# A change to a kernel

A Trainium2 kernel in raw Bass. Each change is traced through the code before it is run; then its result is given, and at the end why.

## The inputs

From the reference program:

~~~python
kernel_name = 'mk_xattn_ffn_d1_seqx_r4_cc21e9'
~~~

The reference program's inputs, by name, type and shape:

~~~text
x: float32 [32, 128, 1024]
ctx_4096: float32 [32, 128, 1024]
L0_xattn_Wq: float32 [128, 128]
L0_xattn_bq: float32 [128]
L0_xattn_Wk: float32 [128, 128]
L0_xattn_bk: float32 [128]
L0_xattn_Wv: float32 [128, 128]
L0_xattn_bv: float32 [128]
L0_xattn_Wo: float32 [128, 128]
L0_xattn_bo: float32 [128]
L0_ffn_gate_w: float32 [8, 1024]
L0_ffn_lora_A: float32 [8, 64, 1024]
L0_ffn_lora_B: float32 [8, 1024, 64]
~~~

## The kernel

This version passes the check below. Parts that the changes do not touch are left out, as marked.

~~~python
from contextlib import ExitStack
import numpy as np
import concourse.bass as bass
from concourse import mybir
F32 = mybir.dt.float32
F32R = mybir.dt.float32r
BF16 = mybir.dt.bfloat16
U32 = mybir.dt.uint32
ALU = mybir.AluOpType
ACT = mybir.ActivationFunctionType
AX_X = mybir.AxisListType.X
P = 128
T = 1024
BATCHES = 32
HEADS = 8
HD = P // HEADS
WINDOW = 16
PAD_LEFT = WINDOW // 2
QT = 16
KT = 32
TILES = T // QT
# ... lines 22 to 27 stand in the diff
PW = P // PAIRS
EXPERTS = 8
RANK = 64
ER = EXPERTS * RANK
FK = T // P
EK = ER // P
HALF = T // 2
ER2 = ER // 2
DW = ER + EXPERTS
D1 = ER2 + EXPERTS
EPS = 1e-5
SCALE = HD ** -0.5
MASKED = -1e30
# ... lines 41 to 43 left out
    def count(self, per, k):
        fixed = per * self.c + k
        return fixed if isinstance(self.j, int) and self.j == 0 else self.j * (2 * per) + fixed
# ... lines 47 to 54 left out
def build(nc, x, ctx, wqkvo, biases, down_w, up_w, ident_in, masks_in, consts_in, out):
    with ExitStack() as stack:
        def sb(name, shape, dt=F32):
            return stack.enter_context(nc.sbuf_tensor(name, shape, dt))
# ... lines 59 to 62 left out
        w_split = sb("w_split", [P, 2, 4 * P], F32R)
        down_split = sb("down_split", [P, 2, FK * DW], F32R)
        up_split = sb("up_split", [P, 2, EK * T], F32R)
        ident = sb("ident", [P, P])
        mask_rows = sb("mask_rows", [P, P], BF16)
        mask_cols = sb("mask_cols", [P, CW], BF16)
# ... lines 69 to 76 stand in the diff
        resid = [resid_pair[:, n * T:(n + 1) * T] for n in range(2)]
# ... lines 78 to 88 stand in the diff
        row_sum = sb("row_sum", [P, TILES])
        row_inv = sb("row_inv", [P, TILES])
        stats = sb("stats", [P, 2, 2, 6])
        moments = sb("moments", [P, 2, 2])
        var_eps = sb("var_eps", [P, 2])
        rstd = sb("rstd", [P, 2])
        shift = sb("shift", [P, 2])
        logits = sb("logits", [P, EXPERTS])
# ... lines 97 to 102 left out
        bank_a = psum("bank_a", T)
        bank_b = [psum(f"bank_b{m}", CW) for m in range(CHUNKS)]
        bank_c = psum("bank_c", T)
        small_in = sem("small_in")
        weights_in = [sem(f"weights_in{n}") for n in range(5)]
        weights_hi, weights_lo = sem("weights_hi"), sem("weights_lo")
        masks_ready, bq_ready = sem("masks_ready"), sem("bq_ready")
        pads_zero = sem("pads_zero")
        q_diag_zero, v_diag_zero = sem("q_diag_zero"), sem("v_diag_zero")
        raw_in = sem("raw_in")
        resid_in = [sem("resid_in0"), sem("resid_in1")]
        stored = [sem("stored0"), sem("stored1")]
        q_placed, v_placed = sem("q_placed"), sem("v_placed")
        q_done, k_done, v_done = sem("q_done"), sem("k_done"), sem("v_done")
        down_done, pv_done, ht_done = sem("down_done"), sem("pv_done"), sem("ht_done")
        scores_done, o_done = sem("scores_done"), sem("o_done")
        up_done, xt_done = sem("up_done"), sem("xt_done")
        q_out, k_out, v_out = sem("q_out"), sem("k_out"), sem("v_out")
        gap_exp, even_out, ht_hi = sem("gap_exp"), sem("even_out"), sem("ht_hi")
        exp_done, xt_hi = sem("exp_done"), sem("xt_hi")
        v_t_done, gate_step, h_done = sem("v_t_done"), sem("gate_step"), sem("h_done")
        attn_done, attn_hi = sem("attn_done"), sem("attn_hi")
        ln1_step, xn_done, xn_hi = sem("ln1_step"), sem("xn_done"), sem("xn_hi")
        ht_lo, max_done, shifted = sem("ht_lo"), sem("max_done"), sem("shifted")
        sum_done, inv_done, prob_t_done = sem("sum_done"), sem("inv_done"), sem("prob_t_done")
        x1_done, ln2_step, xn2_done = sem("x1_done"), sem("ln2_step"), sem("xn2_done")
        ctx_hi, result_done, xt_lo = sem("ctx_hi"), sem("result_done"), sem("xt_lo")
        attn_lo, rstd1, xn_lo = sem("attn_lo"), sem("rstd1"), sem("xn_lo")
        prob_done, rstd2, ctx_lo = sem("prob_done"), sem("rstd2"), sem("ctx_lo")
# ... lines 132 to 147 left out
                    step(*(Batch(j, first + u + d) for d in (1, 0, -1, -2)))
            for i in range(first + 2 * loops, BATCHES + 2):
                step(*(Batch(0, i + d) if 0 <= i + d < BATCHES else None for d in (1, 0, -1, -2)))
        @block.sync
        def _(sp):
# ... lines 153 to 158 stand in the diff
                sp.dma_start(bias[:], biases).then_inc(small_in, 16)
                sp.dma_start(prob[:, 0:P + CW], masks_in).then_inc(small_in, 16)
                sp.dma_start(ident[:], ident_in).then_inc(small_in, 16)
            def step(ahead, cur, prev, old):
                ahead_row, prev_row, old_row = (b and b.row(sp) for b in (ahead, prev, old))
                if ahead:
                    if ahead.c >= 1:
                        sp.wait_ge(ctx_lo, ahead.count(1, 0))
                    sp.dma_start(raw[:], x[ahead_row]).then_inc(raw_in, 16)
                    if ahead.c == 0:
                        constants()
                if prev:
                    if prev.c >= 2:
                        sp.wait_ge(stored[prev.parity], prev.turn(0))
# ... lines 173 to 178 stand in the diff
                    if ahead.c == 0:
                        load_piece(1)
                        load_piece(2)
                        load_piece(3)
                    if ahead.c == 1:
                        sp.wait_ge(weights_lo, 3)
                        load_piece(4)
                if cur:
                    if cur.c >= 1:
# ... lines 188 to 207 stand in the diff
            steps(sp, step)
            sp.wait_ge(stored[0], 16 * (BATCHES // 2))
            sp.wait_ge(stored[1], 16 * (BATCHES // 2))
        @block.tensor
        def _(pe):
            pe.wait_ge(weights_lo, 1)
# ... lines 214 to 219 left out
            def product(*operands):
                for n in range(3):
                    last = one_pass(n, *operands)
                return last
            def project_pass(n, bank, which, source):
# ... lines 225 to 353 stand in the diff
            def split_hi(n):
                _, exact, parts = pieces[n]
                act.wait_ge(weights_in[n], 16)
                nc.scalar.activation(parts[:, 0, :], exact, ACT.Copy).then_inc(weights_hi, 1)
            split_hi(0)
            act.wait_ge(small_in, 16 * 4)
            nc.scalar.activation(mask_rows[:], prob[:, 0:P], ACT.Copy).then_inc(masks_ready, 1)
# ... lines 361 to 428 stand in the diff
        @block.vector
        def _(dve):
            def split_lo(n):
                _, exact, parts = pieces[n]
                dve.wait_ge(weights_hi, n + 1)
                nc.vector.tensor_tensor(parts[:, 1, :], exact, parts[:, 0, :].bitcast(F32),
                                        ALU.subtract).then_inc(weights_lo, 1)
# ... lines 436 to 439 left out
            def layernorm_stats(which, source, semaphore, batch):
# ... lines 441 to 448 left out
                nc.vector.tensor_scalar(var_eps[:, which:which + 1], moments[:, which, 1:2], EPS, None,
                                        ALU.add).then_inc(semaphore, 1)
            def layernorm_shift(which, semaphore, batch):
                nc.vector.scalar_tensor_tensor(shift[:, which:which + 1], moments[:, which, 0:1], -1.0,
                                               rstd[:, which:which + 1], ALU.mult,
                                               ALU.mult).then_inc(semaphore, 1)
# ... lines 455 to 467 stand in the diff
                dve.wait_ge(gate_step, old.count(13, 3))
                fence(gate_step, 2)
                nc.vector.max_index(top_at[:], top[:], logits[:]).then_inc(gate_step, 1)
                dve.wait_ge(gate_step, old.count(13, 5))
                nc.vector.tensor_copy(top_atf[:], top_at[:, 0:2]).then_inc(gate_step, 1)
# ... lines 473 to 486 left out
                nc.vector.tensor_tensor(pick[:, 2, :], pick[:, 0, :], pick[:, 1, :],
                                        ALU.add).then_inc(gate_step, 1)
                dve.wait_ge(gate_step, old.count(13, 13))
            def weigh_experts(old, n):
                experts = slice(n * EXPERTS // 2, (n + 1) * EXPERTS // 2)
                dve.wait_ge(down_done, old.count(2, n + 1))
                if n == 0 and old.c >= 1:
# ... lines 494 to 505 stand in the diff
                if m >= 2 or cur.c >= 1:
                    dve.wait_ge(prob_t_done, cur.count(CHUNKS, m - 1))
                nc.vector.tensor_tensor(prob[:, m % 2 * CW:(m % 2 + 1) * CW].rearrange("p (n j) -> p n j", j=KT), scores,
                                        row_max[:, cols].unsqueeze(2).broadcast_to([P, CT, KT]),
                                        ALU.subtract).then_inc(shifted, 1)
            def weights_sum(cur, m):
                cols = slice(m * CT, (m + 1) * CT)
                dve.wait_ge(exp_done, cur.count(CHUNKS, m + 1))
                nc.vector.tensor_reduce(row_sum[:, cols],
                                        prob[:, m % 2 * CW:(m % 2 + 1) * CW].rearrange("p (n j) -> p n j", j=KT),
                                        AX_X, ALU.add).then_inc(sum_done, 1)
                dve.wait_ge(sum_done, cur.count(CHUNKS, m + 1))
                if m == 0 and cur.c >= 1:
                    dve.wait_ge(prob_done, cur.count(CHUNKS, 0))
# ... lines 520 to 527 stand in the diff
                y = resid[old.parity][:, n * HALF:(n + 1) * HALF]
                dve.wait_ge(up_done, old.count(2, n + 1))
# ... lines 530 to 552 stand in the diff
                    nc.vector.tensor_scalar(raw[:], raw[:], rstd[:, 0:1], shift[:, 0:1], ALU.mult,
# ... lines 554 to 586 stand in the diff
                    for n in range(2):
                        half = slice(n * HALF, (n + 1) * HALF)
                        dve.wait_ge(o_done, prev.count(2, n + 1))
                        nc.vector.scalar_tensor_tensor(x1[:, half], bank_c[:, half], bias[:, 3:4],
                                                       x1[:, half], ALU.add,
                                                       ALU.add).then_inc(x1_done, 1)
# ... lines 593 to 634 stand in the diff
            for padded in (k_sb, v_sb):
                nc.gpsimd.memset(padded[:, 0:PAD_LEFT], 0.0).then_inc(pads_zero, 1)
                nc.gpsimd.memset(padded[:, PAD_LEFT + T:KPAD], 0.0).then_inc(pads_zero, 1)
            nc.gpsimd.memset(q_diag[:], 0.0).then_inc(q_diag_zero, 1)
            pool.wait_ge(small_in, 16 * 4)
            def weights_norm(cur, m):
                cols = slice(m * CT, (m + 1) * CT)
                pool.wait_ge(inv_done, cur.count(CHUNKS, m + 1))
                p3 = prob[:, m % 2 * CW:(m % 2 + 1) * CW].rearrange("p (n j) -> p n j", j=KT)
                nc.gpsimd.tensor_tensor(p3, p3, row_inv[:, cols].unsqueeze(2).broadcast_to([P, CT, KT]),
                                        ALU.mult).then_inc(prob_done, 1)
            def step(ahead, cur, prev, old):
                if ahead:
                    pool.wait_ge(ln1_step, ahead.count(6, 5))
                    nc.gpsimd.tensor_tensor(rstd[:, 0:1], var_eps[:, 0:1], consts[:, 2:3],
                                            ALU.pow).then_inc(rstd1, 1)
# ... lines 651 to 668 stand in the diff
                                            ALU.subtract).then_inc(ctx_lo, 1)
                    if ahead.c == 0:
                        pool.wait_ge(weights_lo, 4)
# ... lines 672 to 677 stand in the diff
    rows = np.arange(P)
    mask_rows = (rows[:, None] == rows[None, :] % QT).astype(np.float32)
    key = np.arange(CW) % KT
    inside = (key[None, :] >= rows[:, None]) & (key[None, :] < rows[:, None] + WINDOW)
    mask_cols = np.where(inside | (rows[:, None] >= QT), 0.0, MASKED).astype(np.float32)
    consts = np.zeros((P, 4 + EXPERTS), np.float32)
# ... lines 684 to 688 left out
    return np.eye(P, dtype=np.float32), np.concatenate([mask_rows, mask_cols], axis=1), consts
def kernel(**inputs):
# ... lines 691 to 698 left out
    down = a["L0_ffn_lora_A"].reshape(ER, T)
    down = np.concatenate([down[:ER2], a["L0_ffn_gate_w"], down[ER2:]], axis=0)
    down = down.T.reshape(FK, P, DW).transpose(1, 0, 2).reshape(P, FK * DW)
    up = a["L0_ffn_lora_B"].transpose(0, 2, 1).reshape(EK, P, T).transpose(1, 0, 2).reshape(P, EK * T)
    ident, masks, consts = shape_constants()
# ... lines 704 to 715 left out
~~~

## The check

Each version is built for the chip and then run in the instruction-level simulator with its race detector on. The run must end, and the outputs must be finite and agree with the reference within bounds. A version can fail by a data race, a semaphore race, a deadlock, NaN or inf, wrong values, a read of memory that it has not written, or a refusal by the build. The simulator fills memory that was never written with NaN and refuses most reads of bytes that still belong to an earlier tile.

## Change 1, to the kernel above

~~~diff
--- before.py
+++ after.py
@@ -22,6 +22,7 @@
 CHUNKS = 4
 CT = TILES // CHUNKS
 CW = CT * KT
+HT = TILES // 2
 GROUPS = 4
 KPAD = T + 2 * PAD_LEFT
 PAIRS = 4
@@ -69,8 +70,8 @@
         bias = sb("bias", [P, 4])
         bq_scaled = sb("bq_scaled", [P, 1])
         consts = sb("consts", [P, 4 + EXPERTS])
-        q_diag = sb("q_diag", [P, HEADS * T])
-        v_diag = sb("v_diag", [P, PAIRS // 2 * PW * TILES])
+        q_diag = sb("q_diag", [P, HEADS * QT * HT])
+        v_diag = sb("v_diag", [P, PAIRS * PW * HT])
         raw = sb("raw", [P, T])
         src_split = sb("src_split", [P, 2, T], F32R)
         resid_pair = sb("resid_pair", [P, 2 * T])
@@ -78,11 +79,13 @@
         q_sb = sb("q_sb", [P, T])
         k_sb = sb("k_sb", [P, KPAD])
         v_sb = sb("v_sb", [P, KPAD])
-        v_t = sb("v_t", [P, PW * TILES])
+        v_t = sb("v_t", [P, 2, PW * HT])
         prob = sb("prob", [P, 2 * CW])
         prob_t = sb("prob_t", [P, TILES * KT])
         attn = sb("attn", [P, T])
-        mid_split = sb("mid_split", [P, 2, T], F32R)
+        xn2 = sb("xn2", [P, T])
+        attn_split = sb("attn_split", [P, 2, T], F32R)
+        xt_split = sb("xt_split", [P, 2, T], F32R)
         h_sb = sb("h_sb", [P, ER])
         ht_split = sb("ht_split", [P, 2, ER], F32R)
         row_max = sb("row_max", [P, TILES])
@@ -153,6 +156,18 @@
             def load_piece(n):
                 source, buffer, _ = pieces[n]
                 sp.dma_start(buffer, source).then_inc(weights_in[n], 16)
+            def place_q(half):
+                w = QT * HT
+                for h in range(HEADS):
+                    rows = slice(HD * h, HD * (h + 1))
+                    sp.dma_start(q_diag[rows, h * w:(h + 1) * w],
+                                 q_sb[rows, half * w:(half + 1) * w]).then_inc(q_placed, 16)
+            def place_v(half):
+                w = PW * HT
+                for g in range(PAIRS):
+                    rows = slice(PW * g, PW * (g + 1))
+                    sp.dma_start(v_diag[rows, g * w:(g + 1) * w],
+                                 v_t[rows, half, :]).then_inc(v_placed, 16)
             def constants():
                 load_piece(0)
                 sp.dma_start(consts[:], consts_in).then_inc(small_in, 16)
@@ -173,6 +188,9 @@
                     if prev.c <= 1:
                         sp.wait_ge(weights_lo, 5)
                     sp.dma_start(resid[prev.parity], x[prev_row]).then_inc(resid_in[prev.parity], 16)
+                if cur:
+                    sp.wait_ge(scores_done, cur.count(CHUNKS, 2))
+                    place_q(1)
                 if ahead:
                     sp.wait_ge(xn_lo, ahead.count(1, 1))
                     sp.dma_start(raw[:], ctx[ahead_row]).then_inc(raw_in, 16)
@@ -188,20 +206,19 @@
                         sp.wait_ge(pv_done, cur.count(CHUNKS, 0))
                     else:
                         sp.wait_ge(v_diag_zero, 1)
-                    sp.wait_ge(v_t_done, cur.count(1, 1))
-                    for g in range(PAIRS):
-                        at = g % 2 * PW * TILES
-                        sp.dma_start(v_diag[PW * g:PW * (g + 1), at:at + PW * TILES],
-                                     v_t[PW * g:PW * (g + 1), :]).then_inc(v_placed, 16)
+                    sp.wait_ge(v_t_done, cur.count(CHUNKS, 2))
+                    place_v(0)
                 if ahead:
                     if ahead.c >= 1:
                         sp.wait_ge(scores_done, ahead.count(CHUNKS, 0))
                     else:
                         sp.wait_ge(q_diag_zero, 1)
                     sp.wait_ge(q_out, ahead.count(1, 1))
-                    for h in range(HEADS):
-                        sp.dma_start(q_diag[HD * h:HD * (h + 1), h * T:(h + 1) * T],
-                                     q_sb[HD * h:HD * (h + 1), :]).then_inc(q_placed, 16)
+                    place_q(0)
+                if cur:
+                    sp.wait_ge(pv_done, cur.count(CHUNKS, 2))
+                    sp.wait_ge(v_t_done, cur.count(CHUNKS, 4))
+                    place_v(1)
                 if old:
                     sp.wait_ge(result_done, old.count(2, 2))
                     sp.dma_start(out[old_row], resid[old.parity]).then_inc(stored[old.parity], 16)
@@ -225,129 +242,148 @@
                 half = slice(n // 3 * HALF, (n // 3 + 1) * HALF)
                 return one_pass(n % 3, bank[:, half], w_split, slice(which * P, (which + 1) * P),
                                 source, half, True, True)
+            def tiles(m, s):
+                return [(t, m % 2 * CT + t) for t in range(s * CT // GROUPS, (s + 1) * CT // GROUPS)]
+            def open_scores(cur, m):
+                if m >= 2 or cur.c >= 1:
+                    pe.wait_ge(shifted, cur.count(CHUNKS, m - 1))
+                nc.tensor.matmul(bank_b[m % 2][:], mask_rows[:], mask_cols[:],
+                                 start=True, stop=False, skip_group_check=True)
+            def scores_group(m, s):
+                for t, n in tiles(m, s):
+                    at = (m * CT + t) * QT
+                    last = nc.tensor.matmul(bank_b[m % 2][:, t * KT:(t + 1) * KT],
+                                            q_diag[:, n:n + (P - 1) * HT + 1:HT],
+                                            k_sb[:, at:at + KT],
+                                            start=False, stop=t == CT - 1, skip_group_check=True)
+                if s == GROUPS - 1:
+                    last.then_inc(scores_done, 1)
+            def weighted_group(m, s):
+                for t, n in tiles(m, s):
+                    at = (m * CT + t) * KT
+                    last = nc.tensor.matmul(bank_b[2 + m % 2][:, t * PW:(t + 1) * PW],
+                                            v_diag[:, n:n + (P - 1) * HT + 1:HT],
+                                            prob_t[:, at:at + KT], start=True, stop=True)
+                if s == GROUPS - 1:
+                    last.then_inc(pv_done, 1)
+            def transposes(bank, source, blocks):
+                for f in blocks:
+                    last = nc.tensor.transpose(bank[:, f * P:(f + 1) * P],
+                                               source[:, f * P:(f + 1) * P], ident[:])
+                return last
+            def down(n, f):
+                lo, hi = ((0, D1), (D1, DW))[n]
+                last = product(bank_a[:, n * HALF:n * HALF + hi - lo], xt_split,
+                               slice(f * P, (f + 1) * P), down_split,
+                               slice(f * DW + lo, f * DW + hi), f == 0, f == FK - 1)
+                if f == FK - 1:
+                    last.then_inc(down_done, 1)
+            def up(n, e):
+                last = product(bank_a[:, n * HALF:(n + 1) * HALF], ht_split,
+                               slice(e * P, (e + 1) * P), up_split,
+                               slice(e * T + n * HALF, e * T + (n + 1) * HALF),
+                               e == 0, e == EK - 1)
+                if e == EK - 1:
+                    last.then_inc(up_done, 1)
             def step(ahead, cur, prev, old):
-                if cur:
-                    pe.wait_ge(ctx_hi, cur.count(1, 1))
-                    pe.wait_ge(ctx_lo, cur.count(1, 1))
-                    if cur.c >= 2:
-                        pe.wait_ge(x1_done, cur.count(2, -2))
-                    pe.wait_ge(q_out, cur.count(1, 1))
-                    for n in range(6):
-                        last = project_pass(n, bank_c, 2, src_split)
-                    last.then_inc(v_done, 1)
-                    for n in range(6):
-                        if n % 3 == 0 and cur.c >= 3:
-                            pe.wait_ge(result_done, cur.count(2, n // 3 - 5))
-                        last = project_pass(n, bank_a, 1, src_split)
-                    last.then_inc(k_done, 1)
+                if old:
+                    pe.wait_ge(xn2_done, old.count(1, 1))
+                    if old.c >= 1:
+                        pe.wait_ge(result_done, old.count(2, 0))
+                    transposes(bank_a, xn2, range(0, 4)).then_inc(xt_done, 1)
+                    transposes(bank_a, xn2, range(4, FK)).then_inc(xt_done, 1)
+                if cur:
+                    pe.wait_ge(k_out, cur.count(1, 1))
+                    for n in range(3):
+                        project_pass(n, bank_c, 2, src_split)
+                    pe.wait_ge(q_placed, cur.count(32 * HEADS, 16 * HEADS))
+                    for m in range(2):
+                        open_scores(cur, m)
+                        for s in range(GROUPS):
+                            scores_group(m, s)
+                            if m == 0 and s < 3:
+                                last = project_pass(3 + s, bank_c, 2, src_split)
+                                if s == 2:
+                                    last.then_inc(v_done, 1)
+                if prev:
+                    pe.wait_ge(v_placed, prev.count(32 * PAIRS, 32 * PAIRS))
                 if old:
                     pe.wait_ge(xt_hi, old.count(2, 2))
                     pe.wait_ge(xt_lo, old.count(2, 2))
-                    if prev:
-                        pe.wait_ge(shifted, prev.count(CHUNKS, CHUNKS))
-                if prev:
-                    pe.wait_ge(v_placed, prev.count(16 * PAIRS, 16 * PAIRS))
-                for m in range(CHUNKS):
+                    if old.c == 0:
+                        pe.wait_ge(weights_lo, 5)
+                for m in range(2, CHUNKS):
                     if prev:
                         pe.wait_ge(prob_t_done, prev.count(CHUNKS, m + 1))
-                        if m >= 2:
-                            pe.wait_ge(attn_done, prev.count(CHUNKS, m - 1))
-                        elif prev.c >= 1:
-                            pe.wait_ge(xt_lo, prev.count(2, m - 1))
+                        pe.wait_ge(attn_done, prev.count(CHUNKS, m - 1))
                     for s in range(GROUPS):
+                        if prev:
+                            weighted_group(m, s)
                         if old:
-                            if m == s == old.c == 0:
-                                pe.wait_ge(weights_lo, 5)
-                            n, f = divmod(m * GROUPS + s, FK)
-                            lo, hi = ((0, D1), (D1, DW))[n]
-                            last = product(bank_b[2 + n][:, 0:hi - lo], mid_split,
-                                           slice(f * P, (f + 1) * P), down_split,
-                                           slice(f * DW + lo, f * DW + hi), f == 0, f == FK - 1)
-                            if f == FK - 1:
-                                last.then_inc(down_done, 1)
-                        if prev:
-                            for t in range(s * CT // GROUPS, (s + 1) * CT // GROUPS):
-                                n = m * CT + t
-                                for rows in (slice(0, P // 2), slice(P // 2, P)):
-                                    last = nc.tensor.matmul(
-                                        bank_b[m % 2][rows, t * PW:(t + 1) * PW],
-                                        v_diag[rows, n:n + (P // 2 - 1) * TILES + 1:TILES],
-                                        prob_t[rows, n * KT:(n + 1) * KT], start=True, stop=True)
-                            if s == GROUPS - 1:
-                                last.then_inc(pv_done, 1)
-                if ahead:
-                    pe.wait_ge(xn_hi, ahead.count(1, 1))
-                    pe.wait_ge(xn_lo, ahead.count(1, 1))
-                    if cur:
-                        pe.wait_ge(v_out, cur.count(1, 1))
-                if cur:
-                    pe.wait_ge(q_placed, cur.count(16 * HEADS, 16 * HEADS))
-                    pe.wait_ge(k_out, cur.count(1, 1))
-                for m in range(CHUNKS):
-                    if m == 1 and old:
-                        pe.wait_ge(h_done, old.count(2, 2))
-                        if cur:
-                            pe.wait_ge(k_out, cur.count(1, 1))
-                        else:
-                            pe.wait_ge(result_done, old.count(2, 0))
-                        for e in range(EK):
-                            last = nc.tensor.transpose(bank_a[:, e * P:(e + 1) * P],
-                                                       h_sb[:, e * P:(e + 1) * P], ident[:])
-                        last.then_inc(ht_done, 1)
-                    if m == 1 and prev:
-                        pe.wait_ge(attn_hi, prev.count(1, 1))
-                        pe.wait_ge(attn_lo, prev.count(1, 1))
-                    if m == 2 and old:
-                        pe.wait_ge(ht_hi, old.count(1, 1))
-                        pe.wait_ge(ht_lo, old.count(1, 1))
-                    if cur:
-                        if m >= 2 and old:
-                            pe.wait_ge(h_done, old.count(2, m - 1))
-                        if m < 2 and cur.c >= 1:
-                            pe.wait_ge(attn_done, cur.count(CHUNKS, m - 1))
-                        nc.tensor.matmul(bank_b[m][:], mask_rows[:], mask_cols[:],
-                                         start=True, stop=False, skip_group_check=True)
-                    for s in range(GROUPS):
-                        if cur:
-                            for t in range(s * CT // GROUPS, (s + 1) * CT // GROUPS):
-                                n = m * CT + t
-                                last = nc.tensor.matmul(
-                                    bank_b[m][:, t * KT:(t + 1) * KT],
-                                    q_diag[:, n:n + (P - 1) * TILES + 1:TILES],
-                                    k_sb[:, n * QT:n * QT + KT],
-                                    start=False, stop=t == CT - 1, skip_group_check=True)
-                            if s == GROUPS - 1:
-                                last.then_inc(scores_done, 1)
-                        if m == 3 and s == 1 and prev:
-                            pe.wait_ge(xn2_done, prev.count(1, 1))
-                            if cur:
-                                pe.wait_ge(shifted, cur.count(CHUNKS, 2))
-                            for f in range(FK):
-                                last = nc.tensor.transpose(bank_b[f // 4][:, f % 4 * P:(f % 4 + 1) * P],
-                                                           attn[:, f * P:(f + 1) * P], ident[:])
-                                if f % 4 == 3:
-                                    last.then_inc(xt_done, 1)
-                        passes = ((0, 1), (2,), (3, 4), (5,))[s]
-                        if m == 0 and ahead:
-                            for n in passes:
+                            down(0, (m - 2) * GROUPS + s)
+                        if m == 3 and ahead:
+                            if s == 0:
+                                pe.wait_ge(xn_hi, ahead.count(1, 1))
+                                pe.wait_ge(xn_lo, ahead.count(1, 1))
+                                if cur:
+                                    pe.wait_ge(v_out, cur.count(1, 1))
+                            for n in ((0, 1), (2,), (3, 4), (5,))[s]:
                                 last = project_pass(n, bank_c, 0, src_split)
                             if s == GROUPS - 1:
                                 last.then_inc(q_done, 1)
-                        if m == 1 and prev:
-                            if s == 0 and ahead:
-                                pe.wait_ge(q_out, ahead.count(1, 1))
-                            for n in passes:
-                                last = project_pass(n, bank_c, 3, mid_split)
+                if cur:
+                    pe.wait_ge(q_placed, cur.count(32 * HEADS, 32 * HEADS))
+                for m in range(2, CHUNKS):
+                    if cur:
+                        open_scores(cur, m)
+                    for s in range(GROUPS):
+                        if cur:
+                            scores_group(m, s)
+                        if m == 2 and old:
+                            down(1, 2 * s)
+                            down(1, 2 * s + 1)
+                        if m == 3 and prev:
+                            if s == 0:
+                                pe.wait_ge(attn_hi, prev.count(1, 1))
+                                pe.wait_ge(attn_lo, prev.count(1, 1))
+                                if ahead:
+                                    pe.wait_ge(q_out, ahead.count(1, 1))
+                                elif cur:
+                                    pe.wait_ge(v_out, cur.count(1, 1))
+                            for n in ((0, 1), (2,), (3, 4), (5,))[s]:
+                                last = project_pass(n, bank_c, 3, attn_split)
                                 if n % 3 == 2:
                                     last.then_inc(o_done, 1)
-                        if m >= 2 and old:
-                            n, e = m - 2, s
-                            last = product(bank_a[:, n * HALF:(n + 1) * HALF], ht_split,
-                                           slice(e * P, (e + 1) * P), up_split,
-                                           slice(e * T + n * HALF, e * T + (n + 1) * HALF),
-                                           e == 0, e == EK - 1)
-                            if e == EK - 1:
-                                last.then_inc(up_done, 1)
+                        if m == 3 and s == 2 and old:
+                            pe.wait_ge(h_done, old.count(2, 2))
+                            transposes(bank_a, h_sb, range(EK)).then_inc(ht_done, 1)
+                if cur:
+                    pe.wait_ge(v_placed, cur.count(32 * PAIRS, 16 * PAIRS))
+                if old:
+                    pe.wait_ge(ht_hi, old.count(1, 1))
+                    pe.wait_ge(ht_lo, old.count(1, 1))
+                for m in range(2):
+                    if cur:
+                        pe.wait_ge(prob_t_done, cur.count(CHUNKS, m + 1))
+                        if cur.c >= 1:
+                            pe.wait_ge(attn_done, cur.count(CHUNKS, m - 1))
+                    for s in range(GROUPS):
+                        if cur:
+                            weighted_group(m, s)
+                        if old:
+                            up(m, s)
+                        if m == 1 and s < 3 and ahead:
+                            if s == 0:
+                                pe.wait_ge(ctx_hi, ahead.count(1, 1))
+                                pe.wait_ge(ctx_lo, ahead.count(1, 1))
+                                if prev:
+                                    pe.wait_ge(x1_done, prev.count(2, 2))
+                                else:
+                                    pe.wait_ge(q_out, ahead.count(1, 1))
+                            project_pass(2 * s, bank_c, 1, src_split)
+                            last = project_pass(2 * s + 1, bank_c, 1, src_split)
+                            if s == 2:
+                                last.then_inc(k_done, 1)
             steps(pe, step)
         @block.scalar
         def _(act):
@@ -361,68 +397,73 @@
             nc.scalar.activation(mask_cols[:], prob[:, P:P + CW], ACT.Copy).then_inc(masks_ready, 1)
             nc.scalar.activation(bq_scaled[:], bias[:, 0:1], ACT.Copy, scale=SCALE).then_inc(bq_ready, 1)
             act.wait_ge(pads_zero, 4)
-            def even_heads(prev, m):
-                act.wait_ge(pv_done, prev.count(CHUNKS, m + 1))
-                if m == 0 and prev.c >= 1:
-                    act.wait_ge(xt_done, prev.count(2, 0))
-                src = bank_b[m % 2][:].rearrange("p (n h i) -> p n h i", h=2, i=QT)
+            def even_heads(b, m):
+                act.wait_ge(pv_done, b.count(CHUNKS, m + 1))
+                if m == 0 and b.c >= 1:
+                    act.wait_ge(attn_lo, b.count(1, 0))
+                src = bank_b[2 + m % 2][:].rearrange("p (n h i) -> p n h i", h=2, i=QT)
                 dst = attn[:, m * CT * QT:(m + 1) * CT * QT]
                 nc.scalar.activation(dst.rearrange("p (n i) -> p n i", i=QT), src[:, :, 0, :],
                                      ACT.Copy, scale=consts[:, 0:1]).then_inc(even_out, 1)
             def exponentials(cur, m):
                 act.wait_ge(shifted, cur.count(CHUNKS, m + 1))
-                nc.scalar.activation(prob[:, m % 2 * CW:(m % 2 + 1) * CW], prob[:, m % 2 * CW:(m % 2 + 1) * CW], ACT.Exp).then_inc(exp_done, 1)
+                half = slice(m % 2 * CW, (m % 2 + 1) * CW)
+                nc.scalar.activation(prob[:, half], prob[:, half], ACT.Exp).then_inc(exp_done, 1)
             def step(ahead, cur, prev, old):
+                if old:
+                    for n in range(2):
+                        act.wait_ge(xt_done, old.count(2, n + 1))
+                        if n == 0 and old.c >= 1:
+                            act.wait_ge(down_done, old.count(2, 0))
+                        half = slice(n * HALF, (n + 1) * HALF)
+                        nc.scalar.activation(xt_split[:, 0, half], bank_a[:, half],
+                                             ACT.Copy).then_inc(xt_hi, 1)
                 if cur:
                     act.wait_ge(v_done, cur.count(1, 1))
                     if cur.c >= 1:
-                        act.wait_ge(v_t_done, cur.count(1, 0))
+                        act.wait_ge(v_t_done, cur.count(CHUNKS, 0))
                     nc.scalar.activation(v_sb[:, PAD_LEFT:PAD_LEFT + T], bank_c[:], ACT.Identity,
                                          bias=bias[:, 2:3]).then_inc(v_out, 1)
-                    act.wait_ge(k_done, cur.count(1, 1))
-                    if cur.c >= 1:
-                        act.wait_ge(scores_done, cur.count(CHUNKS, 0))
-                    nc.scalar.activation(k_sb[:, PAD_LEFT:PAD_LEFT + T], bank_a[:], ACT.Identity,
-                                         bias=bias[:, 1:2]).then_inc(k_out, 1)
                     if cur.c == 0:
                         split_hi(1)
                         split_hi(2)
                         split_hi(3)
-                if prev:
-                    even_heads(prev, 0)
-                    even_heads(prev, 1)
+                    exponentials(cur, 0)
+                    exponentials(cur, 1)
+                if prev:
+                    even_heads(prev, 2)
+                if ahead:
+                    act.wait_ge(q_done, ahead.count(1, 1))
+                    if ahead.c >= 1:
+                        act.wait_ge(q_placed, ahead.count(32 * HEADS, 0))
+                    else:
+                        act.wait_ge(bq_ready, 1)
+                    nc.scalar.activation(q_sb[:].rearrange("p (h i n) -> p h n i", h=2, n=HT),
+                                         bank_c[:].rearrange("p (h n i) -> p h n i", h=2, i=QT),
+                                         ACT.Identity, bias=bq_scaled[:], scale=SCALE).then_inc(q_out, 1)
+                if prev:
+                    even_heads(prev, 3)
                 if old:
                     act.wait_ge(gate_step, old.count(13, 7))
                     nc.scalar.activation(gate[:, 1:2], gate[:, 0:1], ACT.Exp).then_inc(gap_exp, 1)
-                if prev:
-                    even_heads(prev, 2)
-                    even_heads(prev, 3)
-                if ahead:
-                    act.wait_ge(q_done, ahead.count(1, 1))
-                    if ahead.c >= 1:
-                        act.wait_ge(q_placed, ahead.count(16 * HEADS, 0))
-                    else:
-                        act.wait_ge(bq_ready, 1)
-                    nc.scalar.activation(q_sb[:].rearrange("p (i n) -> p n i", n=TILES),
-                                         bank_c[:].rearrange("p (n i) -> p n i", i=QT), ACT.Identity,
-                                         bias=bq_scaled[:], scale=SCALE).then_inc(q_out, 1)
-                if cur:
-                    exponentials(cur, 0)
+                if cur:
+                    exponentials(cur, 2)
                 if old:
                     act.wait_ge(ht_done, old.count(1, 1))
                     if old.c >= 1:
                         act.wait_ge(up_done, old.count(2, 0))
                     nc.scalar.activation(ht_split[:, 0, :], bank_a[:, 0:ER], ACT.Copy).then_inc(ht_hi, 1)
                 if cur:
-                    exponentials(cur, 1)
-                    exponentials(cur, 2)
-                if prev:
-                    for n in range(2):
-                        act.wait_ge(xt_done, prev.count(2, n + 1))
-                        nc.scalar.activation(mid_split[:, 0, n * HALF:(n + 1) * HALF], bank_b[n][:],
-                                             ACT.Copy).then_inc(xt_hi, 1)
-                if cur:
                     exponentials(cur, 3)
+                    even_heads(cur, 0)
+                if ahead:
+                    act.wait_ge(k_done, ahead.count(1, 1))
+                    if ahead.c >= 1:
+                        act.wait_ge(scores_done, ahead.count(CHUNKS, 0))
+                    nc.scalar.activation(k_sb[:, PAD_LEFT:PAD_LEFT + T], bank_c[:], ACT.Identity,
+                                         bias=bias[:, 1:2]).then_inc(k_out, 1)
+                if cur:
+                    even_heads(cur, 1)
                     if cur.c == 0:
                         split_hi(4)
             steps(act, step)
@@ -455,13 +496,13 @@
                 dve.wait_ge(semaphore, batch.count(6, 6))
             def join_heads(prev, m):
                 dve.wait_ge(even_out, prev.count(CHUNKS, m + 1))
-                src = bank_b[m % 2][:].rearrange("p (n h i) -> p n h i", h=2, i=QT)
+                src = bank_b[2 + m % 2][:].rearrange("p (n h i) -> p n h i", h=2, i=QT)
                 dst = attn[:, m * CT * QT:(m + 1) * CT * QT].rearrange("p (n i) -> p n i", i=QT)
                 nc.vector.scalar_tensor_tensor(dst, src[:, :, 1, :], consts[:, 1:2], dst,
                                                ALU.mult, ALU.add).then_inc(attn_done, 1)
             def choose_experts(old):
                 dve.wait_ge(down_done, old.count(2, 1))
-                nc.vector.tensor_copy(logits[:], bank_b[2][:, ER2:D1]).then_inc(gate_step, 1)
+                nc.vector.tensor_copy(logits[:], bank_a[:, ER2:D1]).then_inc(gate_step, 1)
                 dve.wait_ge(gate_step, old.count(13, 1))
                 fence(gate_step, 2)
                 nc.vector.max(top[:], logits[:]).then_inc(gate_step, 1)
@@ -494,12 +535,12 @@
                     dve.wait_ge(ht_done, old.count(1, 0))
                 nc.vector.tensor_tensor(
                     h_sb[:, n * ER2:(n + 1) * ER2].rearrange("p (e r) -> p e r", r=RANK),
-                    bank_b[2 + n][:, 0:ER2].rearrange("p (e r) -> p e r", r=RANK),
+                    bank_a[:, n * HALF:n * HALF + ER2].rearrange("p (e r) -> p e r", r=RANK),
                     pick[:, 2, experts].unsqueeze(2).broadcast_to([P, EXPERTS // 2, RANK]),
                     ALU.mult).then_inc(h_done, 1)
             def scores_shift(cur, m):
                 cols = slice(m * CT, (m + 1) * CT)
-                scores = bank_b[m][:].rearrange("p (n j) -> p n j", j=KT)
+                scores = bank_b[m % 2][:].rearrange("p (n j) -> p n j", j=KT)
                 dve.wait_ge(scores_done, cur.count(CHUNKS, m + 1))
                 nc.vector.tensor_reduce(row_max[:, cols], scores, AX_X, ALU.max).then_inc(max_done, 1)
                 dve.wait_ge(max_done, cur.count(CHUNKS, m + 1))
@@ -520,8 +561,8 @@
                 nc.vector.reciprocal(row_inv[:, cols], row_sum[:, cols]).then_inc(inv_done, 1)
             def weights_transpose(cur, m):
                 dve.wait_ge(prob_done, cur.count(CHUNKS, m + 1))
-                if m == 0 and cur.c >= 1:
-                    dve.wait_ge(pv_done, cur.count(CHUNKS, 0))
+                if cur.c >= 1:
+                    dve.wait_ge(pv_done, cur.count(CHUNKS, m - 3))
                 nc.vector.transpose(prob_t[:, m * CW:(m + 1) * CW],
                                     prob[:, m % 2 * CW:(m % 2 + 1) * CW]).then_inc(prob_t_done, 1)
             def add_mixture(old, n):
@@ -530,23 +571,18 @@
                 nc.vector.tensor_tensor(y, bank_a[:, n * HALF:(n + 1) * HALF], y,
                                         ALU.add).then_inc(result_done, 1)
             def step(ahead, cur, prev, old):
-                if cur:
-                    dve.wait_ge(v_out, cur.count(1, 1))
-                    if cur.c >= 1:
-                        dve.wait_ge(v_placed, cur.count(16 * PAIRS, 0))
-                    windows = bass.AP(tensor=v_sb[:].tensor, offset=0,
-                                      ap=[[KPAD, P], [QT, TILES], [1, KT]])
-                    nc.vector.transpose(v_t[:].rearrange("p (c n) -> p n c", n=TILES),
-                                        windows).then_inc(v_t_done, 1)
-                    if cur.c == 0:
-                        split_lo(1)
-                        split_lo(2)
-                        split_lo(3)
+                if old:
+                    for n in range(2):
+                        half = slice(n * HALF, (n + 1) * HALF)
+                        dve.wait_ge(xt_hi, old.count(2, n + 1))
+                        nc.vector.tensor_tensor(xt_split[:, 1, half], bank_a[:, half],
+                                                xt_split[:, 0, half].bitcast(F32),
+                                                ALU.subtract).then_inc(xt_lo, 1)
                 if ahead:
                     dve.wait_ge(raw_in, ahead.count(32, 16))
                     layernorm_stats(0, raw, ln1_step, ahead)
-                if prev:
-                    join_heads(prev, 0)
+                if cur:
+                    scores_shift(cur, 0)
                 if ahead:
                     dve.wait_ge(rstd1, ahead.count(1, 1))
                     layernorm_shift(0, ln1_step, ahead)
@@ -554,33 +590,55 @@
                                             ALU.add).then_inc(xn_done, 1)
                     dve.wait_ge(xn_done, ahead.count(1, 1))
                     if cur:
-                        dve.wait_ge(k_done, cur.count(1, 1))
+                        dve.wait_ge(v_done, cur.count(1, 1))
                     nc.vector.tensor_copy(src_split[:, 0, :], raw[:]).then_inc(xn_hi, 1)
-                if prev:
-                    join_heads(prev, 1)
+                if cur:
+                    for h in range(2):
+                        dve.wait_ge(v_out, cur.count(1, 1))
+                        if cur.c >= 1:
+                            dve.wait_ge(v_placed, cur.count(32 * PAIRS, 16 * PAIRS * (h - 1)))
+                        windows = bass.AP(tensor=v_sb[:].tensor, offset=h * HT * QT,
+                                          ap=[[KPAD, P], [QT, HT], [1, KT]])
+                        nc.vector.transpose(v_t[:, h, :].rearrange("p (c n) -> p n c", n=HT),
+                                            windows).then_inc(v_t_done, 2)
+                    if cur.c == 0:
+                        split_lo(1)
+                        split_lo(2)
+                        split_lo(3)
+                    weights_sum(cur, 0)
+                    scores_shift(cur, 1)
+                if prev:
+                    join_heads(prev, 2)
+                if cur:
+                    weights_transpose(cur, 0)
+                    weights_sum(cur, 1)
+                if prev:
+                    join_heads(prev, 3)
+                    dve.wait_ge(attn_done, prev.count(CHUNKS, CHUNKS))
+                    if prev.c >= 1:
+                        dve.wait_ge(o_done, prev.count(2, 0))
+                    nc.vector.tensor_copy(attn_split[:, 0, :], attn[:]).then_inc(attn_hi, 1)
                 if old:
                     choose_experts(old)
                     weigh_experts(old, 0)
-                if prev:
-                    join_heads(prev, 2)
-                    join_heads(prev, 3)
+                if cur:
+                    weights_transpose(cur, 1)
+                if ahead:
+                    dve.wait_ge(raw_in, ahead.count(32, 32))
+                    dve.wait_ge(q_done, ahead.count(1, 1))
+                    nc.vector.tensor_copy(src_split[:, 0, :], raw[:]).then_inc(ctx_hi, 1)
                 if old:
                     weigh_experts(old, 1)
-                if prev:
-                    dve.wait_ge(attn_done, prev.count(CHUNKS, CHUNKS))
-                    if old:
-                        dve.wait_ge(down_done, old.count(2, 2))
-                    nc.vector.tensor_copy(mid_split[:, 0, :], attn[:]).then_inc(attn_hi, 1)
-                if cur:
-                    scores_shift(cur, 0)
+                if cur:
+                    scores_shift(cur, 2)
+                    weights_sum(cur, 2)
                 if old:
                     dve.wait_ge(ht_hi, old.count(1, 1))
                     nc.vector.tensor_tensor(ht_split[:, 1, :], bank_a[:, 0:ER],
                                             ht_split[:, 0, :].bitcast(F32),
                                             ALU.subtract).then_inc(ht_lo, 1)
                 if cur:
-                    weights_sum(cur, 0)
-                    scores_shift(cur, 1)
+                    scores_shift(cur, 3)
                 if prev:
                     x1 = resid[prev.parity]
                     dve.wait_ge(resid_in[prev.parity], prev.turn(1))
@@ -593,42 +651,25 @@
                     dve.wait_ge(x1_done, prev.count(2, 2))
                     layernorm_stats(1, x1, ln2_step, prev)
                 if cur:
-                    weights_transpose(cur, 0)
+                    weights_transpose(cur, 2)
+                    weights_sum(cur, 3)
+                    join_heads(cur, 0)
                 if prev:
                     dve.wait_ge(rstd2, prev.count(1, 1))
                     layernorm_shift(1, ln2_step, prev)
-                    dve.wait_ge(attn_lo, prev.count(1, 1))
-                    nc.vector.tensor_scalar(attn[:], x1[:], rstd[:, 1:2], shift[:, 1:2], ALU.mult,
+                    if prev.c >= 1:
+                        dve.wait_ge(xt_done, prev.count(2, 0))
+                    nc.vector.tensor_scalar(xn2[:], x1[:], rstd[:, 1:2], shift[:, 1:2], ALU.mult,
                                             ALU.add).then_inc(xn2_done, 1)
-                if cur:
-                    weights_sum(cur, 1)
-                if ahead:
-                    dve.wait_ge(raw_in, ahead.count(32, 32))
-                    dve.wait_ge(q_done, ahead.count(1, 1))
-                    nc.vector.tensor_copy(src_split[:, 0, :], raw[:]).then_inc(ctx_hi, 1)
-                if cur:
-                    weights_transpose(cur, 1)
-                    scores_shift(cur, 2)
-                    weights_sum(cur, 2)
-                if prev:
-                    for n in range(2):
-                        half = slice(n * HALF, (n + 1) * HALF)
-                        dve.wait_ge(xt_hi, prev.count(2, n + 1))
-                        nc.vector.tensor_tensor(mid_split[:, 1, half], bank_b[n][:],
-                                                mid_split[:, 0, half].bitcast(F32),
-                                                ALU.subtract).then_inc(xt_lo, 1)
                 if old:
                     add_mixture(old, 0)
                 if cur:
-                    scores_shift(cur, 3)
+                    weights_transpose(cur, 3)
+                    join_heads(cur, 1)
                 if old:
                     add_mixture(old, 1)
-                if cur:
-                    weights_sum(cur, 3)
-                    weights_transpose(cur, 2)
-                    weights_transpose(cur, 3)
-                    if cur.c == 0:
-                        split_lo(4)
+                if cur and cur.c == 0:
+                    split_lo(4)
             steps(dve, step)
         @block.gpsimd
         def _(pool):
@@ -651,18 +692,13 @@
                     pool.wait_ge(xn_hi, ahead.count(1, 1))
                     nc.gpsimd.tensor_tensor(src_split[:, 1, :], raw[:], src_split[:, 0, :].bitcast(F32),
                                             ALU.subtract).then_inc(xn_lo, 1)
+                if cur:
+                    weights_norm(cur, 0)
+                    weights_norm(cur, 1)
                 if prev:
                     pool.wait_ge(attn_hi, prev.count(1, 1))
-                    nc.gpsimd.tensor_tensor(mid_split[:, 1, :], attn[:], mid_split[:, 0, :].bitcast(F32),
+                    nc.gpsimd.tensor_tensor(attn_split[:, 1, :], attn[:], attn_split[:, 0, :].bitcast(F32),
                                             ALU.subtract).then_inc(attn_lo, 1)
-                if cur:
-                    weights_norm(cur, 0)
-                if prev:
-                    pool.wait_ge(ln2_step, prev.count(6, 5))
-                    nc.gpsimd.tensor_tensor(rstd[:, 1:2], var_eps[:, 1:2], consts[:, 2:3],
-                                            ALU.pow).then_inc(rstd2, 1)
-                if cur:
-                    weights_norm(cur, 1)
                 if ahead:
                     pool.wait_ge(ctx_hi, ahead.count(1, 1))
                     nc.gpsimd.tensor_tensor(src_split[:, 1, :], raw[:], src_split[:, 0, :].bitcast(F32),
@@ -672,6 +708,11 @@
                         nc.gpsimd.memset(v_diag[:], 0.0).then_inc(v_diag_zero, 1)
                 if cur:
                     weights_norm(cur, 2)
+                if prev:
+                    pool.wait_ge(ln2_step, prev.count(6, 5))
+                    nc.gpsimd.tensor_tensor(rstd[:, 1:2], var_eps[:, 1:2], consts[:, 2:3],
+                                            ALU.pow).then_inc(rstd2, 1)
+                if cur:
                     weights_norm(cur, 3)
             steps(pool, step)
 def shape_constants():
~~~

### Trace

1. Hunks in order.
- Constants: adds `HT = 32`.
- Buffers: `q_diag` goes from 8192 to 4096 columns, and `v_diag` stays 4096. `v_t` becomes `[P, 2, 1024]`. `mid_split` becomes `attn_split` plus `xt_split`, and `xn2` is new.
- SP helpers: `place_q(half)` and `place_v(half)`, incrementing `q_placed` and `v_placed`.
- SP step: half 1 of q after `scores_done` 2, half 0 of v after `v_t_done` 2, half 0 of q, then half 1 of v after `pv_done` 2.
- PE: whole step reordered. Scores use `bank_b[m % 2]`, weighted values `bank_b[2 + m % 2]`, down, up and transposes `bank_a`, and all projections `bank_c`.
- ACT: reordered. `k_out` reads `bank_c`, `xt_hi` reads `bank_a`, and q gets a half-major layout.
- DVE: `join_heads`, logits, `h_sb` and scores banks change, and the step is reordered, with `split_lo(1..3)` at a new place.
- Pool: `weights_norm(cur, 0)` and `(cur, 1)` move before `attn_lo`; `rstd2` moves later.

2. Space. `q_diag` frees 16 KiB per partition; `xn2` adds 4 KiB and the second split buffer 8 KiB. The net is 4 KiB less, so the allocation fits if the old one did.

3. Indices. For `q_diag[:, n:n + (P - 1) * HT + 1:HT]`, the largest n is 31, so the last column is 31 + 127·32 = 4095, inside 4096. `place_q` puts head h at column h·512 + i·32 + n, so stationary column 16h + i is correct. For `v_diag`, group g lies at g·1024 + c·32 + n, giving stationary column 32g + c. The `windows` AP with h = 1 ends at 512 + 31·16 + 31 = 1039, inside KPAD = 1040. These agree with the readers.

4. Counts. `q_placed` gains 2 halves × 8 × 16 = 256 per batch = `32 * HEADS`. `v_placed` gains 128 = `32 * PAIRS`. `v_t_done` gains 2 + 2 = 4 = `CHUNKS`. Could half 1's increments satisfy the wait for half 0? `sp.wait_ge(scores_done, cur.count(CHUNKS, 2))` precedes `place_q(1)`, and PE increments that only after its own half-0 `q_placed` wait, so no. For v, `pv_done` 2 plays the same part.

5. First trip, ahead = batch 0 and the others None (the offsets `(1, 0, -1, -2)` make the step with `ahead.c == 0` have no cur). DVE runs the layernorm of batch 0, waits `rstd1` 1, writes `xn_hi`, later `ctx_hi`. Pool computes `rstd1`, `xn_lo`, then `ctx_lo` 1. PE projects q into `bank_c`; ACT gives `q_out`; PE then waits `q_out` and projects k into `bank_c`; ACT gives `k_out`. SP loads pieces 1 to 3 and places q half 0 after `q_diag_zero`.

6. Pool in the same trip continues past `ctx_lo`:
`if ahead.c == 0:` / `pool.wait_ge(weights_lo, 4)` / `nc.gpsimd.memset(v_diag[:], 0.0)`.
`weights_lo` is raised only in `split_lo`, once per piece. With piece 0 split it stands at 1. Pool therefore stays here until `split_lo(3)` completes on DVE, and cannot reach its next step's instructions. The Trainium skill's architecture page gives each engine its own instruction stream and program counter, so a blocked wait holds what follows it on Pool.

7. Where is `split_lo(1..3)` now? Second trip: ahead = batch 1, cur = batch 0. The removed block at the head of the DVE step had `dve.wait_ge(v_out, ...)`, the v transpose, and `if cur.c == 0: split_lo(1) ... split_lo(3)`, ahead of any layernorm of batch 1. The new DVE order in this trip is:
 - `dve.wait_ge(raw_in, ahead.count(32, 16))` and `layernorm_stats(0, raw, ln1_step, ahead)`;
 - `scores_shift(cur, 0)`;
 - `dve.wait_ge(rstd1, ahead.count(1, 1))`, that is `rstd1` ≥ 2;
 - shift, `xn_done`, `xn_hi`;
 - two transposes to `v_t`;
 - only then `split_lo(1)`, `split_lo(2)`, `split_lo(3)`.

8. Does DVE reach the `rstd1` wait? SP loads x of batch 1 after `ctx_lo` ≥ 1, which Pool gave before blocking, so `raw_in` 48 comes. `scores_done` 1 needs `k_out` 1, half-0 `q_placed` 128 and the masks; at `cur.c == 0` `open_scores` waits nothing for m = 0. All these are available, so DVE arrives at `rstd1` ≥ 2.

9. Who raises `rstd1` to 2? Only `nc.gpsimd.tensor_tensor(rstd[:, 0:1], var_eps[:, 0:1], consts[:, 2:3], ALU.pow).then_inc(rstd1, 1)` at the start of Pool's step for ahead = batch 1. Pool is still in its previous step at `weights_lo` ≥ 4. DVE waits for Pool's `rstd1`, Pool waits for DVE's `split_lo(3)`. Is there another source of `weights_lo`? The omitted DVE lines 436 to 439 sit in the prologue, where `split_lo(0)` belongs. `split_lo(1)` needs `weights_hi` 2, which ACT raises only after `v_out` of cur = batch 0, so a prologue call for pieces 1 to 3 could not stand before the step, and the step prints its own calls. The cycle stays closed.

10. Does anything break it on the other side? ACT does `v_out`, then `split_hi(1..3)`, raising `weights_hi` to 4 without DVE's help, and stops at `exponentials(cur, 0)` and `(cur, 1)`, the second needing `shifted` 2 from DVE. PE issues scores m = 0 and 1 and the v passes, then waits for `q_placed` half 1, `xn_hi` of batch 1 or `prob_t_done`, none of which can free Pool. SP's later waits hang on `xn_lo` of batch 1. Nothing raises `weights_lo`.

11. Faults met before this point? In the first two trips `bank_c` passes q → `q_out` → k → `k_out` → v under waits. `bank_b[0]` is read after `scores_done` while PE writes the other banks; `bank_a` is unused with old None. `prob` is written by DVE after `scores_done`, which follows the mask product. The staging buffers of `pieces` are in omitted lines, so nothing is claimed about them.

12. Remaining places, briefly. In the steady state `bank_a` passes transposes → `xt_lo` → down → `h_done` → `ht_done` → `ht_lo` → up → `result_done`, each under a PE wait. `attn` is guarded by `attn_lo` in `even_heads`, `xn2` by `xt_done`, and `prob_t` by `pv_done` at m − 3. No other fault shows there.

13. Weighing: the cycle of steps 6 to 9 depends on no timing; it occurs in the second trip on every schedule, before outputs are stored. The forecast is a deadlock between DVE's `rstd1` wait and Pool's `weights_lo` wait.

Verdict before the run: it deadlocks (chance of passing: 3 in 100).

### Result

The version deadlocked.

~~~text
DeadlockException: Deadlock detected!
simulate(): machine quiescent with 20 timeline(s) still parked — deadlock:
  core 0 I-2093: parked on SemWait { wait: SyncWait { sync_type: semaphore, id: 148, ant_name: Some("shifted"), wait_mode: sem_ge_imm, wait_value: Some(2), wait_reg: None }, receive_overhead_ns: 8 }
  core 0 I-2396: parked on SemWait { wait: SyncWait { sync_type: semaphore, id: 159, ant_name: Some("rstd1"), wait_mode: sem_ge_imm, wait_value: Some(2), wait_reg: None }, receive_overhead_ns: 7 }
  core 0 I-3361: parked on SemWait { wait: SyncWait { sync_type: semaphore, id: 107, ant_name: Some("weights_lo"), wait_mode: sem_ge_imm, wait_value: Some(4), wait_reg: None }, receive_overhead_ns: 35 }
[cut]
~~~

## Trying a fix

Step 9 found it: `rstd1` 2 is DVE's wait, `weights_lo` 4 is Pool's, and `shifted` 2 is ACT's consequent wait; the message is then cut. A repair must run `split_lo(1)` to `split_lo(3)` before DVE's `rstd1` wait, preserving Pool's guard on `v_diag`.

~~~diff
--- before.py
+++ after.py
@@ -584,4 +584,8 @@
                 if cur:
                     scores_shift(cur, 0)
+                    if cur.c == 0:
+                        split_lo(1)
+                        split_lo(2)
+                        split_lo(3)
                 if ahead:
                     dve.wait_ge(rstd1, ahead.count(1, 1))
@@ -602,8 +606,4 @@
                         nc.vector.transpose(v_t[:, h, :].rearrange("p (c n) -> p n c", n=HT),
                                             windows).then_inc(v_t_done, 2)
-                    if cur.c == 0:
-                        split_lo(1)
-                        split_lo(2)
-                        split_lo(3)
                     weights_sum(cur, 0)
                     scores_shift(cur, 1)
~~~

ACT raises `weights_hi` to 4 after `v_out` without needing DVE, so the three splits finish, Pool clears `v_diag` and then raises `rstd1`. No count or allocation changes. `scores_shift(cur, 0)` waits only on PE work already supplied. The later waits recounted through the trips with old also close. The remaining risk is a fault the early stop hid, mainly in the left-out staging buffers or the reordered `bank_a` and `attn` uses. Chance of passing: 77 in 100.

The patched version passed the check.

The pass confirms that splitting pieces 1 to 3 earlier opens the cycle and that no hidden fault stops this check; the patched version was not run on a chip. It cures the fault: DVE now raises `weights_lo` to 4 before it waits for `rstd1` 2, and Pool's wait before its memset of `v_diag` stays. The staging buffers of `pieces` stand in left-out lines, so for them only the passing check speaks. "A repair must run" is too strong: by the printed waits, Pool's wait and memset could instead follow its `rstd1` increment in the next step. "Waits only on PE work" omits DVE's own `max_done`.

## Why change 1 failed

The deciding rule comes from the code, with the architecture page's one instruction stream per engine: a wait holds back all that follows it on its engine, the increment that another engine needs included. Before the change DVE split those pieces straight after the v transpose, ahead of the layernorm, so Pool was released. A chip would hang too by that rule (not run).

The trace in hindsight. The forecast was right, and steps 6 to 9 decided it. Step 9's placing of `split_lo(0)` rested on left-out lines, but the stop in the second trip bears it out: DVE had by then passed `q_done` 1, which PE gives only after `pe.wait_ge(weights_lo, 1)`, and the printed DVE step has no `split_lo(0)`. Step 12 found no other fault, and the patched version's pass agrees. Its list is loose: "transposes → `xt_lo` → down → `h_done` → `ht_done` → `ht_lo` → up" claims each is "under a PE wait", yet `ht_done` is PE's own increment after the transposes, and PE waits `ht_hi` and `ht_lo` there. Step 10 is wrong that ACT stops at `exponentials(cur, 0)`: `scores_shift(cur, 0)` raises `shifted` to 1 before the `rstd1` wait, so ACT stops only at `exponentials(cur, 1)`, as the parked wait for `shifted` 2 shows.

To carry over. When a block that raises a semaphore moves below a wait for another engine's increment, find where that engine stands in each trip in which the block runs: check that no wait for the moved increments, its own or that of an engine it waits for in turn, comes before the increment now waited for.
